# A change to a kernel

A Trainium2 kernel in raw Bass. Each change is traced through the code before it is run; then its result is given, and at the end why.

## The inputs

The reference program's inputs, by name, type and shape:

~~~text
L0_attn_x: float32 [32, 512, 256]
L0_attn_Wq: float32 [256, 256]
L0_attn_bq: float32 [256]
L0_attn_Wk: float32 [256, 256]
L0_attn_bk: float32 [256]
L0_attn_Wv: float32 [256, 256]
L0_attn_bv: float32 [256]
L0_attn_Wp: float32 [256, 256]
L0_attn_bp: float32 [256]
L0_attn_Wo: float32 [256, 256]
L0_attn_bo: float32 [256]
L0_attn_u: float32 [1, 16, 1, 16]
L0_attn_v: float32 [1, 16, 1, 16]
L0_ffn_gate_w: float32 [256, 8]
L0_ffn_w1: float32 [8, 256, 1024]
L0_ffn_w2: float32 [8, 1024, 256]
~~~

## The kernel

This version passes the check below. Parts that the changes do not touch are left out, as marked.

~~~python
from contextlib import ExitStack
import numpy as np
import concourse.bass as bass
from concourse import mybir
ALU = mybir.AluOpType
ACT = mybir.ActivationFunctionType
F32 = mybir.dt.float32
F32R = mybir.dt.float32r
BF16 = mybir.dt.bfloat16
AX_X = mybir.AxisListType.X
P = 128
D = 256
DC = D // P
B = 32
S = 512
TT = S // P
H = 16
# ... lines 18 to 23 stand in the diff
CAP = 2 * S // NE
HALF = B // 2
GB = 4
# ... lines 27 to 30 left out
def wait(eng, sem, value):
    if isinstance(value, int) and value <= 0:
        return
    eng.wait_ge(sem, value)
def wait_alone(eng, sem, value):
    wait(eng, sem, value)
    if not isinstance(value, int):
        eng.nop(nofuse=True)
# ... lines 39 to 50 left out
    def sb(self, name, shape, dt=F32):
        return self.ctx.enter_context(self.nc.sbuf_tensor(f"{self.phase}_{name}", shape, dt))
    def ps(self, name, shape):
        return self.ctx.enter_context(self.nc.psum_tensor(f"{self.phase}_{name}", shape, F32))
    def sem(self, name):
        return self.ctx.enter_context(self.nc.semaphore(f"{self.phase}_{name}"))
def shape_constants():
    pos = np.arange(S, dtype=np.float32)
    idx = np.arange(D // 2, dtype=np.float32)
    inv = (np.float32(1.0) / np.float32(10000.0) ** (np.float32(2.0) * idx / np.float32(D))).astype(np.float32)
    ang = (pos[:, None] * inv[None, :]).astype(np.float32)
    sinusoid = np.ascontiguousarray(np.concatenate([np.sin(ang), np.cos(ang)], axis=-1).astype(np.float32).T)
    ident = np.eye(P, dtype=np.float32)
    spread = np.zeros((P, P), np.float32)
    for q in range(4):
# ... lines 66 to 75 stand in the diff
        m = Memory(nc, ctx, "norm")
        ident = m.sb("ident", [P, P])
        gw = m.sb("gw", [P, DC, NE])
        gws = m.sb("gws", [P, 2, DC, NE], F32R)
        xin = m.sb("xin", [P, 2, TT, D])
        xn = m.sb("xn", [P, 2, TT, D])
# ... lines 82 to 89 left out
        const_in = m.sem("const_in")
# ... lines 91 to 102 left out
        stored = [m.sem(f"stored{s}") for s in range(2)]
        with nc.Block() as block:
# ... lines 105 to 159 left out
            def _(act):
                act.wait_ge(split, 1)
                def keep_scores(b, s):
                    act.wait_ge(scored, b + 1)
                    act.activation(gate[:, bass.ds(b, 1)], gp[:, s:s + 1, 0:TT * NE].rearrange("p o (t e) -> p o t e", e=NE),
                                   ACT.Copy).then_inc(kept, 1)
                def body(i):
                    for s in range(2):
# ... lines 168 to 179 stand in the diff
                pe.wait_ge(const_in, 32)
                pe.wait_ge(split, 3)
                def scores(b, s):
                    pe.wait_ge(low, b + 1)
                    wait(pe, kept, b - 1)
                    for t in range(TT):
                        for k, (w, a) in enumerate(SPLITS):
# ... lines 187 to 210 left out
        inv = m.sb("inv", [P, B * TT])
        probs = m.sb("probs", [P, B, TT, NE])
        by_tile = m.sb("by_tile", [P, TT, B, NE])
        rows = m.sb("rows", [P, 2, S])
# ... lines 215 to 219 left out
        slot = m.sb("slot", [P, 2, S])
# ... lines 221 to 223 left out
        const_in = m.sem("const_in")
# ... lines 225 to 227 left out
        row = m.sem("row")
# ... lines 229 to 231 left out
        stored = m.sem("stored")
# ... lines 233 to 304 left out
def gather_phase(nc, slots_d, slot_t, xn_d, xin_d):
    with ExitStack() as ctx:
# ... lines 307 to 313 left out
        const_in = m.sem("const_in")
# ... lines 315 to 321 left out
        stored = [m.sem(f"stored{s}") for s in range(2)]
# ... lines 323 to 327 left out
        with nc.Block() as block:
# ... lines 329 to 388 left out
            def _(pe):
                def body(i):
                    for s in range(2):
# ... lines 392 to 396 left out
                        for k in range(4):
# ... lines 398 to 403 left out
                            ins.then_inc(gathered, 1)
                first_apart(pe, B // 2, body)
def attention_phase(nc, w, consts, xt_d, xs_d, att_d):
# ... lines 407 to 409 left out
    NX = 4
    HEADS = B * H
    UNITS = B * NQ
    with ExitStack() as ctx:
# ... lines 414 to 438 stand in the diff
        val = m.sb("val", [P, TT, H, 32])
        xo = m.sb("xo", [P, 2, TT, S + 1])
# ... lines 441 to 449 stand in the diff
        op = m.ps("op", [P, S])
        mp = m.ps("mp", [P, S])
        const_in = m.sem("const_in")
        set_up = m.sem("set_up")
        set_hi = m.sem("set_hi")
        p_full = m.sem("p_full")
        p_hi = m.sem("p_hi")
        p_lo = m.sem("p_lo")
        ones_set = m.sem("ones_set")
        edge_set = m.sem("edge_set")
        xt_in = m.sem("xt_in")
        q_full = m.sem("q_full")
        q_high = m.sem("q_high")
        q_low = m.sem("q_low")
        k_full = m.sem("k_full")
        k_high = m.sem("k_high")
        k_low = m.sem("k_low")
        v_full = m.sem("v_full")
        v_staged = m.sem("v_staged")
        v_ready = m.sem("v_ready")
        qv_ready = m.sem("qv_ready")
        qu_ready = m.sem("qu_ready")
        x_full = m.sem("x_full")
# ... lines 473 to 475 left out
        s_full = m.sem("s_full")
# ... lines 477 to 481 left out
        o_full = m.sem("o_full")
        o_out = m.sem("o_out")
# ... lines 484 to 494 stand in the diff
                sp.dma_start(ident[:, :], ident_d).then_inc(const_in, 16)
# ... lines 496 to 516 stand in the diff
                def write_x(b, k):
                    slot, turn = k % NX, b * NQ + k // NX
                    wait_alone(sp, x_out, (b * H + k) * 2 + 2)
                    wait_alone(sp, x_shifted[slot], turn * 16)
                    sp.dma_start(xs_d[slot].rearrange("(t p c) -> p t c", t=TT, c=S + 1), xo[:, k % 2]).then_inc(x_written[slot], 16)
                def read_x(b, k):
                    slot, turn = k % NX, b * NQ + k // NX
                    wait_alone(sp, x_written[slot], (turn + 1) * 16)
# ... lines 525 to 538 stand in the diff
                write_x(0, 2)
                read_x(0, 1)
                def body(b):
                    first = isinstance(b, int) and b == 0
                    last = isinstance(b, int) and b == B - 1
                    for k in range(H):
                        if not (last and k + LEAD >= H):
                            write_x(b, k + LEAD)
                        if not (last and k + LEAD - 1 >= H):
# ... lines 548 to 561 stand in the diff
                wait_alone(pool, ones_set, 1)
# ... lines 563 to 580 stand in the diff
                    pool.tensor_copy(val[:, :, :, 0:HD], vst[:, :, :].rearrange("p t (h v) -> p t h v", h=H)).then_inc(v_ready, 1)
# ... lines 582 to 631 stand in the diff
                        act.wait_ge(x_written[(k - 2) % NX], (b * NQ + (k - 2) // NX + 1) * 16)
                    for half in range(2):
                        act.wait_ge(x_full, n * 2 + half + 1)
                        act.activation(xo[:, k % 2, 2 * half:2 * half + 2, 1:S + 1], xp[:, :, :], ACT.Copy).then_inc(x_out, 1)
# ... lines 636 to 647 stand in the diff
                    first = isinstance(b, int) and b == 0
                    last = isinstance(b, int) and b == B - 1
# ... lines 650 to 660 stand in the diff
                            x_evacuate(b, k + LEAD)
                        for t in range(TT):
                            act.wait_ge(max_ready, n + 1)
                            act.activation(shared[:, k % 4, t], shared[:, k % 4, t], ACT.Exp, bias=nm[:, k % 4, t:t + 1],
# ... lines 665 to 668 left out
            def _(dve):
                dve.wait_ge(const_in, 16 * CONST_LOADS)
# ... lines 671 to 701 stand in the diff
                    dve.tensor_tensor(vst[:, 2 * half:2 * half + 2], mp[:, :].rearrange("p (t n) -> p t n", t=2),
                                      bv[:, :].unsqueeze(1).to_broadcast([P, 2, D]), ALU.add).then_inc(v_staged, 1)
                def add(b, k, t):
                    n = b * H + k
# ... lines 706 to 708 left out
                    wait_alone(dve, s_full, n * TT + t + 1)
                    dve.tensor_tensor_reduce(out=shared[:, k % 4, t], in0=sp_[:, t % 2], in1=shifted[:, k % NX, t], scale=1.0,
                                             scalar=NEG, op0=ALU.add, op1=ALU.max,
                                             accum_out=mx[:, k % 4, t:t + 1]).then_inc(added, 1)
                def t_evacuate(b, k, t):
                    n = b * H + k
                    dve.wait_ge(t_full, n * TT + t + 1)
                    if t == 0:
                        wait(dve, o_full, n - 1)
                    dve.tensor_copy(pt[:, k % 2, t], tp[:, t % 2]).then_inc(t_out, 1)
# ... lines 719 to 728 stand in the diff
                    first = isinstance(b, int) and b == 0
                    last = isinstance(b, int) and b == B - 1
# ... lines 731 to 756 stand in the diff
                        t_evacuate(B, k - LAG, t)
                invert(B - 1, NQ - 1)
# ... lines 759 to 789 stand in the diff
                        for k, (wi, xi) in enumerate(SPLITS):
                            for c in range(DC):
                                ins = pe.matmul(mp[:, t * D:(t + 1) * D], xt[:, xi, c, tok:tok + P], wv[:, wi, c, :],
                                                start=(k == 0 and c == 0), stop=(k == 2 and c == DC - 1))
                    ins.then_inc(v_full, 1)
                def position(b, k, half):
                    n = b * H + k
                    if half == 0:
                        pe.wait_ge(qv_ready, n + 1)
# ... lines 799 to 818 stand in the diff
                    wait(pe, t_out, n * TT + c - 1)
                    for t in range(TT):
                        ins = pe.transpose(tp[:, c % 2, t * P:(t + 1) * P], shared[:, k % 4, t, c * P:(c + 1) * P], ident[:, :])
                    ins.then_inc(t_full, 1)
                def times_values(b, k):
                    n = b * H + k
                    pe.wait_ge(v_ready, b + (1 if k >= 0 else 0))
                    if k % QH == 0:
                        wait(pe, o_out, b * NQ + k // QH)
                    for c in range(TT):
                        pe.wait_ge(t_out, n * TT + c + 1)
                        for t in range(TT):
# ... lines 831 to 849 stand in the diff
                def body(b):
                    first = isinstance(b, int) and b == 0
# ... lines 852 to 872 stand in the diff
                                position(b, k + LEAD, t // 2)
                        if not (first and k < LAG):
                            times_values(b, k - LAG)
                ends_apart(pe, B, body)
                for k in range(LAG):
# ... lines 878 to 885 stand in the diff
        w1s = m.sb("w1s", [P, DC, F])
        w2s = m.sb("w2s", [P, FC, D])
        w1p = m.sb("w1p", [P, 2, DC, F], F32R)
        w2p = m.sb("w2p", [P, 2, FC, D], F32R)
        xf = m.sb("xf", [P, 2, DC, GB, CAP])
        xp = m.sb("xp", [P, 2, 2, DC, GB * CAP], F32R)
# ... lines 892 to 1043 left out
def combine_phase(nc, x, Wo, bo, slot_col_d, slot_d, prob_d, y_d, att_d, out):
    with ExitStack() as ctx:
        m = Memory(nc, ctx, "out")
        wo = m.sb("wo", [P, DC, D])
        bob = m.sb("bob", [P, D])
# ... lines 1049 to 1052 left out
        y = m.sb("y", [P, 2, NE, D])
        att = m.sb("att", [P, 2, DC, S])
        xi = m.sb("xi", [P, 2, TT, D])
# ... lines 1056 to 1062 stand in the diff
        b_in = [m.sem(f"b_in{s}") for s in range(2)]
        placed = m.sem("placed")
        a_full = m.sem("a_full")
        f_full = m.sem("f_full")
        a_out = m.sem("a_out")
        f_out = m.sem("f_out")
        biased = m.sem("biased")
        summed = m.sem("summed")
        stored = [m.sem(f"stored{s}") for s in range(2)]
        with nc.Block() as block:
# ... lines 1073 to 1087 left out
            def _(pool):
# ... lines 1089 to 1095 left out
                def body(i):
                    last = isinstance(i, int) and i == B // 2 - 1
                    for s in range(2):
                        b = i * 2 + s
                        if not (last and s):
                            load_rows(b + 1, 1 - s)
                        wait_alone(pool, b_in[s], (i + 1) * 48)
                        wait_alone(pool, a_out, (b - 1) * 2)
                        pool.tensor_tensor(xb[:, s], xi[:, s], bob[:, :].unsqueeze(1).to_broadcast([P, TT, D]), ALU.add).then_inc(biased, 1)
                ends_apart(pool, B // 2, body)
# ... lines 1106 to 1111 stand in the diff
                        dve.wait_ge(rows_in[s], (i + 1) * 32)
                        wait(dve, f_full, (b - 1) * 2)
# ... lines 1114 to 1130 stand in the diff
                    act.wait_ge(summed, (b + 1) * 2)
                    act.dma_start(out[bass.ds(b, 1)].rearrange("o (t p) d -> p (o t) d", p=P), res[:, s]).then_inc(stored[s], 16)
                def body(i):
                    for s in range(2):
                        b = i * 2 + s
                        wait(act, summed, (b - 1) * 2)
                        for k in range(2):
                            act.wait_ge(f_full, b * 2 + k + 1)
                            act.activation(ffn[:, s, 2 * k:2 * k + 2], fp[:, 2 * s + k], ACT.Copy).then_inc(f_out, 1)
# ... lines 1140 to 1143 left out
                for s in range(2):
                    act.wait_ge(stored[s], B // 2 * 16)
            @block.tensor
            def _(pe):
                pe.wait_ge(const_in, 48)
                def body(i):
# ... lines 1150 to 1161 stand in the diff
                        for k in range(2):
                            for t in range(2):
                                tok = (2 * k + t) * P
                                for e in range(NE):
                                    ins = pe.matmul(fp[:, 2 * s + k, t], back[:, s, e, tok:tok + P], y[:, s, e], start=(e == 0), stop=(e == NE - 1))
                            ins.then_inc(f_full, 1)
# ... lines 1168 to 1210 left out
~~~

## The check

Each version is built for the chip and then run in the instruction-level simulator with its race detector on. The run must end, and the outputs must be finite and agree with the reference within bounds. A version can fail by a data race, a semaphore race, a deadlock, NaN or inf, wrong values, a read of memory that it has not written, or a refusal by the build. The simulator fills memory that was never written with NaN and refuses most reads of bytes that still belong to an earlier tile. The race detector takes semaphore waits and drains, with what follows from them, as order. Queue order serves between TensorE's matmuls and transposes, except in the row-tile case below; on another engine it does not order a compute instruction's write after an earlier compute instruction's read, whatever the distance. It also counts as data races, when nothing orders them, two engines on one PSUM bank and 32-partition quadrant, reads included; two matmuls from different row tiles of one tiling mode into one bank and quadrant; and two Pool instructions in which different Q7 cores both read or both write the same 16 partitions, the cores being counted from each operand's start partition. A wait on an engine's compute instruction covers its earlier compute instructions. Most reads of SBUF or PSUM bytes last written under another tensor's name are refused, padding included.

## Change 1, to the kernel above

~~~diff
--- before.py
+++ after.py
@@ -18,6 +18,10 @@
 HD = D // H
 NQ = 4
 QH = H // NQ
+PH = 2
+NP = H // PH
+PR = PH * HD
+COPIES = P // PR
 NE = 8
 F = 1024
 FC = F // P
@@ -66,10 +70,11 @@
         spread[32 * q + HD, 32 * q:32 * q + 32] = 1.0
     slots = np.tile(np.arange(CAP, dtype=np.float32), (P, 1))
     slot_col = np.arange(P, dtype=np.float32).reshape(P, 1)
-    keep = np.zeros((P, QH), np.float32)
-    for hh in range(QH):
-        for part in range(2):
-            keep[64 * part + HD * hh:64 * part + HD * (hh + 1), hh] = 1.0
+    keep = np.zeros((P, PH), np.float32)
+    for hh in range(PH):
+        for copy in range(COPIES):
+            row = copy * PH * HD + HD * hh
+            keep[row:row + HD, hh] = 1.0
     return sinusoid, ident, spread, slots, slot_col, keep
 def norm_phase(nc, x, gate_w, ident_d, xn_d, xt_d, gate):
     with ExitStack() as ctx:
@@ -168,12 +173,13 @@
                         b = i * 2 + s
                         act.wait_ge(aggr, (b + 1) * TT)
                         act.activation(sd[:, s], mv[:, s, :, 1], ACT.Sqrt, bias=eps[:, :]).then_inc(root, 1)
-                        if not (isinstance(i, int) and b == 0):
-                            keep_scores(b - 1, 1 - s)
                         act.wait_ge(turned, b + 1)
                         wait(act, stored[s], i * 32)
                         act.activation(xts[:, s, 0], tp[:, s], ACT.Copy).then_inc(high, 1)
+                        if not (isinstance(i, int) and i == 0):
+                            keep_scores(b - 2, s)
                 first_apart(act, B // 2, body)
+                keep_scores(B - 2, 0)
                 keep_scores(B - 1, 1)
             @block.tensor
             def _(pe):
@@ -414,25 +420,25 @@
         m = Memory(nc, ctx, "att")
         ident = m.sb("ident", [P, P])
         spread = m.sb("spread", [P, P])
-        keep = m.sb("keep", [P, QH])
-        bias_u = m.sb("bias_u", [P, NQ])
-        bias_v = m.sb("bias_v", [P, NQ])
-        bias_k = m.sb("bias_k", [P, NQ])
-        bias_p = m.sb("bias_p", [P, NQ])
-        raw = m.sb("raw", [P, 3, NQ])
+        keep = m.sb("keep", [P, PH])
+        bias_u = m.sb("bias_u", [P, NP])
+        bias_v = m.sb("bias_v", [P, NP])
+        bias_k = m.sb("bias_k", [P, NP])
+        bias_p = m.sb("bias_p", [P, NP])
+        raw = m.sb("raw", [P, 3, NP])
         bv = m.sb("bv", [P, D])
-        wq = m.sb("wq", [P, 2, DC, NQ, P], F32R)
-        wk = m.sb("wk", [P, 2, DC, NQ, P], F32R)
+        wq = m.sb("wq", [P, 2, DC, NP, P], F32R)
+        wk = m.sb("wk", [P, 2, DC, NP, P], F32R)
         wv = m.sb("wv", [P, 2, DC, D], F32R)
-        pos = m.sb("pos", [P, 2, NQ, S], F32R)
+        pos = m.sb("pos", [P, NP, S], F32R)
         shared = m.sb("shared", [P, 4, TT, S])
         shifted = m.sb("shifted", [P, NX, TT, S])
-        wst = shared[:, 0:3, :, :].rearrange("p k t s -> p k (t s)")
+        wst = shared[:, :, 0, :].rearrange("p k (c n) -> p k c n", c=DC)
         sinus = shifted[:, 0].rearrange("p t s -> p (t s)")[:, 0:DC * S].rearrange("p (c s) -> p c s", c=DC)
-        wpd = shifted[:, 1].rearrange("p t s -> p (t s)")[:, 0:DC * NQ * P].rearrange("p (c q n) -> p c q n", c=DC, q=NQ)
+        wpd = shifted[:, 1].rearrange("p t s -> p (t s)")[:, 0:DC * NP * P].rearrange("p (c q n) -> p c q n", c=DC, q=NP)
         xt = m.sb("xt", [P, 2, DC, S], F32R)
         qd = m.sb("qd", [P, 2, 2, S], F32R)
-        kd = m.sb("kd", [P, 2, 2, S], F32R)
+        kd = m.sb("kd", [P, 4, S], F32R)
         qu = m.sb("qu", [P, QH, S], F32R)
         qv = m.sb("qv", [P, QH, S], F32R)
         vst = m.sb("vst", [P, TT, D])
@@ -441,9 +447,8 @@
         mx = m.sb("mx", [P, 4, TT])
         nm = m.sb("nm", [P, 4, TT])
         pt = m.sb("pt", [P, 2, TT, S])
-        osb = m.sb("osb", [P, 2, S])
-        inv = m.sb("inv", [P, S])
-        on = m.sb("on", [P, 2, QH, P])
+        osb = m.sb("osb", [P, S])
+        on = m.sb("on", [P, QH, P])
         xp = m.ps("xp", [P, 2, S])
         sp_ = m.ps("sp", [P, 2, S])
         tp = m.ps("tp", [P, 2, S])
@@ -484,11 +489,13 @@
         r_full = m.sem("r_full")
         r_out = m.sem("r_out")
         o_scaled = m.sem("o_scaled")
-        o_stored = [m.sem(f"o_stored{k}") for k in range(2)]
-        def doubled(weight):
-            return weight.rearrange("(c p) (q n) -> p c q n", p=P, q=NQ)
+        o_stored = m.sem("o_stored")
         def columns(vector):
-            return vector.rearrange("(q n) -> n q", q=NQ)
+            return vector.rearrange("(q n) -> n q", q=NP)
+        def copies(weight):
+            return weight.rearrange("p (q n) -> p q n", q=NP).unsqueeze(2).to_broadcast([P, NP, COPIES, PR])
+        def of_copies(tile):
+            return tile.rearrange("p q (r n) -> p q r n", r=COPIES)
         with nc.Block() as block:
             @block.sync
             def _(sp):
@@ -496,21 +503,13 @@
                 sp.dma_start(spread[:, :], spread_d).then_inc(const_in, 16)
                 sp.dma_start(keep[:, :], keep_d).then_inc(const_in, 16)
                 sp.dma_start(sinus, sin_d.rearrange("(c p) t -> p c t", p=P)).then_inc(const_in, 16)
-                for half in range(2):
-                    rows = slice(64 * half, 64 * half + 64)
-                    for c in range(DC):
-                        at = slice(c * P, (c + 1) * P)
-                        for dst, name in ((wst[:, 0], "Wq"), (wst[:, 1], "Wk")):
-                            to = dst[:, 0:DC * NQ * P].rearrange("p (c q n) -> p c q n", c=DC, q=NQ)
-                            sp.dma_start(to[:, c, :, rows], w[name][at].rearrange("p (q n) -> p q n", q=NQ)).then_inc(const_in, 16)
-                        sp.dma_start(wpd[:, c, :, rows], w["Wp"][at].rearrange("p (q n) -> p q n", q=NQ)).then_inc(const_in, 16)
-                    sp.dma_start(raw[rows, 0], columns(w["bq"]), allow_slow_non_contiguous=True).then_inc(const_in, 16)
-                    sp.dma_start(raw[rows, 1], columns(w["u"]), allow_slow_non_contiguous=True).then_inc(const_in, 16)
-                    sp.dma_start(raw[rows, 2], columns(w["v"]), allow_slow_non_contiguous=True).then_inc(const_in, 16)
-                    sp.dma_start(bias_k[rows], columns(w["bk"]), allow_slow_non_contiguous=True).then_inc(const_in, 16)
-                    sp.dma_start(bias_p[rows], columns(w["bp"]), allow_slow_non_contiguous=True).then_inc(const_in, 16)
-                sp.dma_start(wst[:, 2, 0:DC * D].rearrange("p (c n) -> p c n", c=DC),
-                             w["Wv"].rearrange("(c p) n -> p c n", p=P)).then_inc(const_in, 16)
+                for k, name in enumerate(("Wq", "Wk", "Wv", "Wp")):
+                    sp.dma_start(wst[:, k], w[name].rearrange("(c p) n -> p c n", p=P)).then_inc(const_in, 16)
+                for copy in range(COPIES):
+                    rows = slice(PR * copy, PR * (copy + 1))
+                    for to, name in ((raw[rows, 0], "bq"), (raw[rows, 1], "u"), (raw[rows, 2], "v"),
+                                     (bias_k[rows], "bk"), (bias_p[rows], "bp")):
+                        sp.dma_start(to, columns(w[name]), allow_slow_non_contiguous=True).then_inc(const_in, 16)
                 sp.dma_start(bv[:, :], w["bv"].partition_broadcast(P)).then_inc(const_in, 16)
                 def load_xt(b):
                     sp.dma_start(xt[:, :, :, :].bitcast(F32), xt_d[bass.ds(b, 1)].rearrange("o p k c t -> p (o k) c t")).then_inc(xt_in, 16)
@@ -525,14 +524,13 @@
                     wait_alone(sp, added, (b * H + k - NX + 1) * TT)
                     sp.dma_start(shifted[:, slot], xs_d[slot][S:S + S * S].rearrange("(t p c) -> p t c", t=TT, c=S)).then_inc(x_shifted[slot], 16)
                 def store_o(b, q):
-                    u = b * NQ + q
-                    wait_alone(sp, o_scaled, u + 1)
+                    wait_alone(sp, o_scaled, b * NQ + q + 1)
                     for t in range(TT):
                         dst = att_d[bass.ds(b + q // NQ, 1)].rearrange("o (q h v) t -> (o q) v h t", q=NQ, h=QH)
-                        sp.dma_start(dst[q % NQ, :, :, t * P:(t + 1) * P], on[32 * t:32 * t + HD, q % 2]).then_inc(o_stored[q % 2], 16)
+                        sp.dma_start(dst[q % NQ, :, :, t * P:(t + 1) * P], on[32 * t:32 * t + HD]).then_inc(o_stored, 16)
                 load_xt(0)
-                wait_alone(sp, p_lo, NQ)
-                wait_alone(sp, set_up, 4)
+                sp.wait_ge(p_lo, 2 * NP)
+                sp.wait_ge(set_up, SET_UP)
                 write_x(0, 0)
                 write_x(0, 1)
                 read_x(0, 0)
@@ -548,14 +546,13 @@
                             read_x(b, k + LEAD - 1)
                         if k % QH == 0 and not (first and k < 2 * QH):
                             store_o(b, k // QH - 2)
-                        if k == 2 * QH + 1 and not last:
-                            wait_alone(sp, k_full, b * NQ + NQ)
+                        if k == 10 and not last:
+                            wait_alone(sp, k_full, b * NP + NP)
                             load_xt(b + 1)
                 ends_apart(sp, B, body)
                 store_o(B - 1, NQ - 2)
                 store_o(B - 1, NQ - 1)
-                for k in range(2):
-                    wait_alone(sp, o_stored[k], UNITS // 2 * TT * 16)
+                sp.wait_ge(o_stored, UNITS * TT * 16)
             @block.gpsimd
             def _(pool):
                 pool.memset(val[:, :, :, :], 0.0).then_inc(ones_set, 1)
@@ -563,18 +560,18 @@
                 pool.memset(val[:, :, :, HD:HD + 1], 1.0).then_inc(ones_set, 1)
                 pool.memset(xo[:, :, :, 0:1], 0.0).then_inc(edge_set, 1)
                 wait_alone(pool, const_in, 16 * CONST_LOADS)
-                def keep_head(dst, src, h):
-                    return pool.tensor_scalar(dst[:, h], src.bitcast(F32), keep[:, h:h + 1], None, ALU.mult)
-                def heads_v(b, q):
-                    u = b * NQ + q
-                    wait_alone(pool, q_low, u * 2 + 2)
-                    for h in range(QH):
-                        wait_alone(pool, x_full, ((u - 1) * QH + h + 1) * 2)
-                        keep_head(qv, qd[:, q % 2, 1], h).then_inc(qv_ready, 1)
-                def head_u(b, q, h):
-                    u = b * NQ + q
-                    wait_alone(pool, s_full, ((u - 1) * QH + h + 1) * TT)
-                    keep_head(qu, qd[:, q % 2, 0], h).then_inc(qu_ready, 1)
+                def keep_head(dst, src, h, slot):
+                    return pool.tensor_scalar(dst[:, slot], src.bitcast(F32), keep[:, h:h + 1], None, ALU.mult)
+                def heads_v(b, p):
+                    v = b * NP + p
+                    wait_alone(pool, q_low, v * 2 + 2)
+                    for h in range(PH):
+                        wait_alone(pool, x_full, (v * PH + h - 3) * 2)
+                        keep_head(qv, qd[:, p % 2, 1], h, (p * PH + h) % 4).then_inc(qv_ready, 1)
+                def head_u(b, p, h):
+                    v = b * NP + p
+                    wait_alone(pool, s_full, (v * PH + h - 3) * TT)
+                    keep_head(qu, qd[:, p % 2, 0], h, (p * PH + h) % 4).then_inc(qu_ready, 1)
                 def values(b):
                     wait_alone(pool, v_staged, b * 2 + 2)
                     wait_alone(pool, o_full, b * H)
@@ -582,50 +579,51 @@
                 def scale_o(b, q):
                     u = b * NQ + q
                     wait_alone(pool, r_out, u + 1)
-                    wait_alone(pool, o_stored[q % 2], (u - q % 2) * (TT * 8))
-                    pool.tensor_tensor(on[:, q % 2], osb[:, q % 2].rearrange("p (h t) -> p h t", h=QH),
-                                       inv[:, :].rearrange("p (h t) -> p h t", h=QH), ALU.mult).then_inc(o_scaled, 1)
-                wait_alone(pool, ones_set, 2)
-                heads_v(0, 0)
-                for h in range(QH):
-                    head_u(0, 0, h)
+                    pool.tensor_tensor(on[:, :, :], osb[:, :].rearrange("p (h t) -> p h t", h=QH), on[:, :, :],
+                                       ALU.mult).then_inc(o_scaled, 1)
+                pool.wait_ge(ones_set, 2)
+                for p in range(2):
+                    heads_v(0, p)
+                    head_u(0, p, 0)
+                    head_u(0, p, 1)
                 def body(b):
                     first = isinstance(b, int) and b == 0
                     last = isinstance(b, int) and b == B - 1
-                    for q in range(NQ):
-                        ahead = not (last and q == NQ - 1)
+                    for p in range(NP):
+                        ahead = not (last and p + 2 >= NP)
                         if ahead:
-                            heads_v(b, q + 1)
-                            head_u(b, q + 1, 0)
-                        if q == 0:
+                            heads_v(b, p + 2)
+                            head_u(b, p + 2, 0)
+                        if p == 0:
                             values(b)
                         if ahead:
-                            for h in range(1, QH):
-                                head_u(b, q + 1, h)
-                        if not (first and q == 0):
-                            scale_o(b, q - 1)
+                            head_u(b, p + 2, 1)
+                        if p % 2 and not (first and p == 1):
+                            scale_o(b, p // 2 - 1)
                 ends_apart(pool, B, body)
                 scale_o(B - 1, NQ - 1)
             @block.scalar
             def _(act):
                 act.wait_ge(const_in, 16 * CONST_LOADS)
-                act.activation(wq[:, 0].rearrange("p c q n -> p (c q n)"), wst[:, 0, 0:DC * NQ * P], ACT.Copy).then_inc(set_hi, 1)
-                act.activation(wk[:, 0].rearrange("p c q n -> p (c q n)"), wst[:, 1, 0:DC * NQ * P], ACT.Copy).then_inc(set_hi, 1)
-                act.activation(wv[:, 0].rearrange("p c n -> p (c n)"), wst[:, 2, 0:DC * D], ACT.Copy).then_inc(set_hi, 1)
-                for q in range(NQ):
-                    act.wait_ge(p_full, q + 1)
-                    act.activation(pos[:, 0, q], mp[:, :], ACT.Identity, bias=bias_p[:, q:q + 1]).then_inc(p_hi, 1)
-                def q_highs(b, q):
-                    u = b * NQ + q
-                    act.wait_ge(q_full, u + 1)
-                    wait(act, qu_ready, (u - 1) * QH)
-                    act.activation(qd[:, q % 2, 0], mp[:, :], ACT.Identity, bias=bias_u[:, q % NQ:q % NQ + 1]).then_inc(q_high, 1)
-                    act.activation(qd[:, q % 2, 1], mp[:, :], ACT.Identity, bias=bias_v[:, q % NQ:q % NQ + 1]).then_inc(q_high, 1)
-                def k_highs(b, q):
-                    u = b * NQ + q
-                    act.wait_ge(k_full, u + 1)
-                    wait(act, s_full, (u - 1) * QH * TT)
-                    act.activation(kd[:, q % 2, 0], mp[:, :], ACT.Identity, bias=bias_k[:, q % NQ:q % NQ + 1]).then_inc(k_high, 1)
+                for c in range(DC):
+                    act.activation(of_copies(wq[:, 0, c]), copies(wst[:, 0, c]), ACT.Copy).then_inc(set_hi, 1)
+                    act.activation(of_copies(wk[:, 0, c]), copies(wst[:, 1, c]), ACT.Copy).then_inc(set_hi, 1)
+                    act.activation(of_copies(wpd[:, c]), copies(wst[:, 3, c]), ACT.Copy).then_inc(set_hi, 1)
+                act.activation(wv[:, 0], wst[:, 2], ACT.Copy).then_inc(set_hi, 1)
+                for p in range(NP):
+                    act.wait_ge(p_full, p + 1)
+                    act.activation(pos[:, p], mp[:, :], ACT.Identity, bias=bias_p[:, p:p + 1]).then_inc(p_hi, 1)
+                def q_highs(b, p):
+                    v = b * NP + p
+                    act.wait_ge(q_full, v + 1)
+                    wait(act, qu_ready, (v - 1) * PH)
+                    for k, bias in enumerate((bias_u, bias_v)):
+                        act.activation(qd[:, p % 2, k], mp[:, :], ACT.Identity, bias=bias[:, p % NP:p % NP + 1]).then_inc(q_high, 1)
+                def k_highs(b, p):
+                    v = b * NP + p
+                    act.wait_ge(k_full, v + 1)
+                    wait(act, s_full, (v - 3) * PH * TT)
+                    act.activation(kd[:, p % 4], mp[:, :], ACT.Identity, bias=bias_k[:, p % NP:p % NP + 1]).then_inc(k_high, 1)
                 def x_evacuate(b, k):
                     n = b * H + k
                     if not (isinstance(b, int) and b * H + k < 2):
@@ -636,12 +634,13 @@
                 def o_evacuate(b, q):
                     u = b * NQ + q
                     act.wait_ge(o_full, (u + 1) * QH)
-                    wait(act, o_scaled, u - 1)
-                    act.activation(osb[:, q % 2], op[:, :], ACT.Copy).then_inc(o_out, 1)
+                    wait(act, o_scaled, u)
+                    act.activation(osb[:, :], op[:, :], ACT.Copy).then_inc(o_out, 1)
                 act.wait_ge(set_up, 2)
                 act.wait_ge(edge_set, 1)
-                q_highs(0, 0)
-                k_highs(0, 0)
+                for p in range(2):
+                    q_highs(0, p)
+                    k_highs(0, p)
                 for k in range(LEAD):
                     x_evacuate(0, k)
                 def body(b):
@@ -650,11 +649,9 @@
                     for k in range(H):
                         q, hh = k // QH, k % QH
                         n = b * H + k
-                        ahead = not (last and q == NQ - 1)
-                        if hh == 0 and ahead:
-                            q_highs(b, q + 1)
-                        if hh == 1 and ahead:
-                            k_highs(b, q + 1)
+                        if k % 2 == 0 and not (last and k + 4 >= H):
+                            q_highs(b, k // 2 + 2)
+                            k_highs(b, k // 2 + 2)
                         if hh == 2 and not (first and q == 0):
                             o_evacuate(b, q - 1)
                         if not (last and k + LEAD >= H):
@@ -671,31 +668,30 @@
                 dve.tensor_tensor(bias_u[:, :], raw[:, 0], raw[:, 1], ALU.add).then_inc(set_up, 1)
                 dve.tensor_tensor(bias_v[:, :], raw[:, 0], raw[:, 2], ALU.add).then_inc(set_up, 1)
                 dve.wait_ge(set_up, 2)
-                dve.wait_ge(set_hi, 3)
-                dve.tensor_tensor(wq[:, 1].rearrange("p c q n -> p (c q n)"), wst[:, 0, 0:DC * NQ * P],
-                                  wq[:, 0].rearrange("p c q n -> p (c q n)").bitcast(F32), ALU.subtract)
-                dve.tensor_tensor(wk[:, 1].rearrange("p c q n -> p (c q n)"), wst[:, 1, 0:DC * NQ * P],
-                                  wk[:, 0].rearrange("p c q n -> p (c q n)").bitcast(F32), ALU.subtract).then_inc(set_up, 1)
-                dve.tensor_tensor(wv[:, 1].rearrange("p c n -> p (c n)"), wst[:, 2, 0:DC * D],
-                                  wv[:, 0].rearrange("p c n -> p (c n)").bitcast(F32), ALU.subtract).then_inc(set_up, 1)
-                dve.wait_ge(set_up, 4)
-                def less_high(out, psum, bias, rows=slice(0, P)):
-                    high_part, low_part = out
-                    return dve.scalar_tensor_tensor(low_part[rows], psum[rows], bias[rows], high_part[rows].bitcast(F32),
-                                                    ALU.add, ALU.subtract)
-                for q in range(NQ):
-                    dve.wait_ge(p_hi, q + 1)
-                    less_high((pos[:, 0, q], pos[:, 1, q]), mp, bias_p[:, q:q + 1]).then_inc(p_lo, 1)
-                def q_lows(b, q):
-                    u = b * NQ + q
-                    dve.wait_ge(q_high, u * 2 + 2)
+                dve.wait_ge(set_hi, 3 * DC + 1)
+                for c in range(DC):
+                    for k, weight in enumerate((wq, wk)):
+                        dve.tensor_tensor(of_copies(weight[:, 1, c]), copies(wst[:, k, c]), of_copies(weight[:, 0, c]).bitcast(F32),
+                                          ALU.subtract).then_inc(set_up, 1)
+                dve.tensor_tensor(wv[:, 1], wst[:, 2], wv[:, 0].bitcast(F32), ALU.subtract).then_inc(set_up, 1)
+                dve.wait_ge(set_up, SET_UP)
+                def to_low(part, bias, rows):
+                    return dve.scalar_tensor_tensor(part[rows], mp[rows], bias[rows], part[rows].bitcast(F32), ALU.add, ALU.subtract)
+                KEY_LOWS = (slice(PR, 2 * PR), slice(3 * PR, P))
+                QUERY_LOWS = slice(2 * PR, P)
+                for p in range(NP):
+                    dve.wait_ge(p_hi, p + 1)
+                    for rows in KEY_LOWS:
+                        to_low(pos[:, p], bias_p[:, p:p + 1], rows).then_inc(p_lo, 1)
+                def q_lows(b, p):
+                    v = b * NP + p
+                    dve.wait_ge(q_high, v * 2 + 2)
                     for k, bias in enumerate((bias_u, bias_v)):
-                        less_high((qd[:, q % 2, k], qd[:, q % 2, k]), mp, bias[:, q % NQ:q % NQ + 1],
-                                  slice(64, P)).then_inc(q_low, 1)
-                def k_lows(b, q):
-                    u = b * NQ + q
-                    dve.wait_ge(k_high, u + 1)
-                    less_high((kd[:, q % 2, 0], kd[:, q % 2, 1]), mp, bias_k[:, q % NQ:q % NQ + 1]).then_inc(k_low, 1)
+                        to_low(qd[:, p % 2, k], bias[:, p % NP:p % NP + 1], QUERY_LOWS).then_inc(q_low, 1)
+                def k_lows(b, p):
+                    dve.wait_ge(k_high, b * NP + p + 1)
+                    for rows in KEY_LOWS:
+                        to_low(kd[:, p % 4], bias_k[:, p % NP:p % NP + 1], rows).then_inc(k_low, 1)
                 def stage_v(b, half):
                     dve.wait_ge(v_full, b * 2 + half + 1)
                     wait(dve, v_ready, b)
@@ -719,10 +715,11 @@
                 def invert(b, q):
                     u = b * NQ + q
                     dve.wait_ge(r_full, u + 1)
-                    wait(dve, o_scaled, u)
-                    dve.reciprocal(inv[:, :], mp[:, :]).then_inc(r_out, 1)
-                q_lows(0, 0)
-                k_lows(0, 0)
+                    wait(dve, o_stored, u * (TT * 16))
+                    dve.reciprocal(on[:, :, :].rearrange("p h t -> p (h t)"), mp[:, :]).then_inc(r_out, 1)
+                for p in range(2):
+                    q_lows(0, p)
+                    k_lows(0, p)
                 stage_v(0, 0)
                 stage_v(0, 1)
                 def body(b):
@@ -731,26 +728,22 @@
                     for k in range(H):
                         q, hh = k // QH, k % QH
                         n = b * H + k
-                        ahead = not (last and q == NQ - 1)
+                        ahead = k % 2 == 0 and not (last and k + 4 >= H)
                         for t in range(TT):
                             add(b, k, t)
                             if t == 0 and ahead:
-                                if hh == 0:
-                                    q_lows(b, q + 1)
-                                if hh == 1:
-                                    k_lows(b, q + 1)
-                            if t == 0 and q == NQ - 1 and not last:
-                                if hh == 2:
-                                    stage_v(b + 1, 0)
-                                if hh == 3:
-                                    stage_v(b + 1, 1)
+                                q_lows(b, k // 2 + 2)
+                            if t == 0 and hh == 3 and not (first and q == 0):
+                                invert(b, q - 1)
+                            if t == 1 and ahead:
+                                k_lows(b, k // 2 + 2)
+                            if t == 1 and k in (H - 3, H - 1) and not last:
+                                stage_v(b + 1, (k - (H - 3)) // 2)
                             if t == TT - 1:
                                 dve.wait_ge(added, n * TT + TT)
                                 dve.tensor_scalar(nm[:, k % 4], mx[:, k % 4], -0.25, None, ALU.mult).then_inc(max_ready, 1)
                             if not (first and k < LAG):
                                 t_evacuate(b, k - LAG, t)
-                        if hh == 3 and not (first and q == 0):
-                            invert(b, q - 1)
                 ends_apart(dve, B, body)
                 for k in range(LAG):
                     for t in range(TT):
@@ -759,31 +752,32 @@
             @block.tensor
             def _(pe):
                 pe.wait_ge(const_in, 16 * CONST_LOADS)
-                for q in range(NQ):
-                    wait(pe, p_lo, q)
+                pe.wait_ge(set_hi, 3 * DC + 1)
+                for q in range(NP):
+                    wait(pe, p_lo, 2 * q)
                     for c in range(DC):
                         ins = pe.matmul(mp[:, :], wpd[:, c, q, :], sinus[:, c, :], start=(c == 0), stop=(c == DC - 1))
                     ins.then_inc(p_full, 1)
-                pe.wait_ge(set_up, 4)
-                pe.wait_ge(p_lo, NQ)
-                def project(weight, q, sem):
+                pe.wait_ge(set_up, SET_UP)
+                pe.wait_ge(p_lo, 2 * NP)
+                def project(weight, p, sem):
                     for k, (wi, xi) in enumerate(SPLITS):
                         for c in range(DC):
-                            ins = pe.matmul(mp[:, :], weight[:, wi, c, q % NQ, :], xt[:, xi, c, :],
+                            ins = pe.matmul(mp[:, :], weight[:, wi, c, p % NP, :], xt[:, xi, c, :],
                                             start=(k == 0 and c == 0), stop=(k == 2 and c == DC - 1))
                     ins.then_inc(sem, 1)
-                def project_q(b, q):
-                    u = b * NQ + q
-                    pe.wait_ge(xt_in, (b + 1 + q // NQ) * 16)
-                    wait(pe, k_low, u)
-                    wait(pe, r_out, u - 2)
-                    project(wq, q, q_full)
-                def project_k(b, q):
-                    u = b * NQ + q
-                    pe.wait_ge(q_low, u * 2 + 2)
-                    project(wk, q, k_full)
-                def project_v(b, half):
-                    pe.wait_ge(k_low, b * NQ + 1)
+                def project_q(b, p, after_r, after_v):
+                    pe.wait_ge(xt_in, (b + 1 + p // NP) * 16)
+                    wait(pe, k_low, (b * NP + p) * 2)
+                    wait(pe, r_out, after_r)
+                    wait(pe, v_staged, after_v)
+                    project(wq, p, q_full)
+                def project_k(b, p):
+                    pe.wait_ge(q_low, (b * NP + p + 1) * 2)
+                    project(wk, p, k_full)
+                def project_v(b, half, after_k, after_r):
+                    wait(pe, k_low, after_k)
+                    wait(pe, r_out, after_r)
                     wait(pe, v_staged, b * 2 + half)
                     for t in range(2):
                         tok = (2 * half + t) * P
@@ -799,20 +793,16 @@
                     wait(pe, x_out, n * 2 + half)
                     for t in range(2):
                         tok = (2 * half + t) * P
-                        for part in range(2):
-                            ins = pe.matmul(xp[:, t, :], qv[:, k % QH, tok:tok + P], pos[:, part, k // QH % NQ, :],
-                                            start=(part == 0), stop=(part == 1))
+                        ins = pe.matmul(xp[:, t, :], qv[:, k % 4, tok:tok + P], pos[:, k // PH % NP, :], start=True, stop=True)
                     ins.then_inc(x_full, 1)
                 def content(b, k, t):
                     n = b * H + k
                     if t == 0:
                         pe.wait_ge(qu_ready, n + 1)
-                        pe.wait_ge(k_low, b * NQ + k // QH + 1)
+                        pe.wait_ge(k_low, (b * NP + k // PH + 1) * 2)
                     wait(pe, added, n * TT + t - 1)
-                    for part in range(2):
-                        ins = pe.matmul(sp_[:, t % 2, :], qu[:, k % QH, t * P:(t + 1) * P], kd[:, k // QH % 2, part, :],
-                                        start=(part == 0), stop=(part == 1))
-                    ins.then_inc(s_full, 1)
+                    pe.matmul(sp_[:, t % 2, :], qu[:, k % 4, t * P:(t + 1) * P], kd[:, k // PH % 4, :],
+                              start=True, stop=True).then_inc(s_full, 1)
                 def turn(b, k, c):
                     n = b * H + k
                     pe.wait_ge(exp_done, (n + 1) * TT)
@@ -831,19 +821,17 @@
                             ins = pe.matmul(op[32 * t:32 * t + 32, k % QH * P:(k % QH + 1) * P], val[:, c, k % H, :],
                                             pt[:, k % 2, c, t * P:(t + 1) * P], start=(c == 0), stop=(c == TT - 1))
                     ins.then_inc(o_full, 1)
-                def spread_sums(b, q, after_k, after_v):
+                def spread_sums(b, q, after_k):
                     u = b * NQ + q
                     pe.wait_ge(o_out, u + 1)
-                    pe.wait_ge(k_low, after_k)
-                    if after_v is not None:
-                        pe.wait_ge(v_staged, after_v)
+                    wait(pe, k_low, after_k)
                     wait(pe, r_out, u)
-                    pe.matmul(mp[:, :], spread[:, :], osb[:, q % 2, :], start=True, stop=True).then_inc(r_full, 1)
-                project_q(0, 0)
-                project_k(0, 0)
-                project_v(0, 0)
-                project_v(0, 1)
-                pe.wait_ge(v_staged, 2)
+                    pe.matmul(mp[:, :], spread[:, :], osb[:, :], start=True, stop=True).then_inc(r_full, 1)
+                for p in range(2):
+                    project_q(0, p, 0, 0)
+                    project_k(0, p)
+                project_v(0, 0, 4, 0)
+                project_v(0, 1, 4, 0)
                 for k in range(LEAD):
                     position(0, k, 0)
                     position(0, k, 1)
@@ -852,21 +840,18 @@
                     last = isinstance(b, int) and b == B - 1
                     for k in range(H):
                         q, hh = k // QH, k % QH
-                        ahead = not (last and q == NQ - 1)
-                        if hh == 0 and ahead:
-                            project_q(b, q + 1)
-                        if hh == 1 and ahead:
-                            project_k(b, q + 1)
-                        if q == NQ - 1 and not last:
-                            if hh == 2:
-                                project_v(b + 1, 0)
-                            if hh == 3:
-                                project_v(b + 1, 1)
+                        ahead = k % 2 == 0 and not (last and k + 4 >= H)
+                        pairs = B * NP if last and k + 3 >= H else b * NP + k // 2 + 3
+                        if ahead:
+                            project_q(b, k // 2 + 2, b * NQ + k // 4 - 1, b * 2 + 2 + (k == H - 2))
+                        if hh == 3 and not (first and q == 0):
+                            spread_sums(b, q - 1, pairs * 2)
                         for t in range(TT):
                             content(b, k, t)
-                            if t == 1 and hh == 3 and not (first and q == 0):
-                                spread_sums(b, q - 1, b * NQ + q + (2 if ahead else 1),
-                                            (b + 2) * 2 if q == NQ - 1 and not last else None)
+                            if t == 1 and ahead:
+                                project_k(b, k // 2 + 2)
+                            if t == 1 and k in (H - 3, H - 1) and not last:
+                                project_v(b + 1, (k - (H - 3)) // 2, pairs * 2, b * NQ + k // 4)
                             if not (first and k < LAG):
                                 turn(b, k - LAG, t)
                             if t % 2 and not (last and k + LEAD >= H):
@@ -878,8 +863,9 @@
                     for t in range(TT):
                         turn(B, k - LAG, t)
                     times_values(B, k - LAG)
-                spread_sums(B - 1, NQ - 1, UNITS, None)
-CONST_LOADS = 4 + 2 * (3 * DC + 5) + 2
+                spread_sums(B - 1, NQ - 1, B * NP * 2)
+CONST_LOADS = 4 + 4 + COPIES * 5 + 1
+SET_UP = 2 + 2 * DC + 1
 def ffn_phase(nc, w1, w2, xin_d, y_d):
     with ExitStack() as ctx:
         m = Memory(nc, ctx, "ffn")
@@ -1056,7 +1042,7 @@
         xb = m.sb("xb", [P, 2, TT, D])
         ffn = m.sb("ffn", [P, 2, TT, D], BF16)
         res = m.sb("res", [P, 2, TT, D])
-        ap = m.ps("ap", [P, 2, 2, D])
+        ap = m.ps("ap", [P, 2, 2, 2, D])
         fp = m.ps("fp", [P, 4, 2, D])
         const_in = m.sem("const_in")
         rows_in = [m.sem(f"rows_in{s}") for s in range(2)]
@@ -1106,6 +1092,17 @@
             @block.vector
             def _(dve):
                 dve.wait_ge(const_in, 48)
+                def finish(b, s, turn):
+                    dve.wait_ge(biased, b + 1)
+                    wait(dve, stored[s], turn * 16)
+                    for k in range(2):
+                        dve.wait_ge(a_full, b * 2 + k + 1)
+                        dve.tensor_tensor(res[:, s, 2 * k:2 * k + 2], ap[:, s, k], xb[:, s, 2 * k:2 * k + 2], ALU.add).then_inc(a_out, 1)
+                    dve.wait_ge(a_out, b * 2 + 2)
+                    for k in range(2):
+                        dve.wait_ge(f_out, b * 2 + k + 1)
+                        dve.tensor_tensor(res[:, s, 2 * k:2 * k + 2], res[:, s, 2 * k:2 * k + 2],
+                                          ffn[:, s, 2 * k:2 * k + 2], ALU.add).then_inc(summed, 1)
                 def body(i):
                     for s in range(2):
                         b = i * 2 + s
@@ -1114,17 +1111,10 @@
                         for e in range(NE):
                             dve.scalar_tensor_tensor(back[:, s, e], srow[:, s, e], slot_col[:, 0:1], prow[:, s, e],
                                                      ALU.is_equal, ALU.mult).then_inc(placed, 1)
-                        dve.wait_ge(biased, b + 1)
-                        wait(dve, stored[s], i * 16)
-                        for k in range(2):
-                            dve.wait_ge(a_full, b * 2 + k + 1)
-                            dve.tensor_tensor(res[:, s, 2 * k:2 * k + 2], ap[:, k], xb[:, s, 2 * k:2 * k + 2], ALU.add).then_inc(a_out, 1)
-                        dve.wait_ge(a_out, b * 2 + 2)
-                        for k in range(2):
-                            dve.wait_ge(f_out, b * 2 + k + 1)
-                            dve.tensor_tensor(res[:, s, 2 * k:2 * k + 2], res[:, s, 2 * k:2 * k + 2],
-                                              ffn[:, s, 2 * k:2 * k + 2], ALU.add).then_inc(summed, 1)
+                        if not (isinstance(i, int) and b == 0):
+                            finish(b - 1, 1 - s, i + s - 1)
                 first_apart(dve, B // 2, body)
+                finish(B - 1, 1, B // 2 - 1)
             @block.scalar
             def _(act):
                 def store(b, s):
@@ -1150,12 +1140,12 @@
                     for s in range(2):
                         b = i * 2 + s
                         pe.wait_ge(b_in[s], (i + 1) * 48)
-                        wait(pe, a_out, b * 2)
+                        wait(pe, a_out, (b - 1) * 2)
                         for k in range(2):
                             for t in range(2):
                                 tok = (2 * k + t) * P
                                 for c in range(DC):
-                                    ins = pe.matmul(ap[:, k, t], att[:, s, c, tok:tok + P], wo[:, c], start=(c == 0), stop=(c == DC - 1))
+                                    ins = pe.matmul(ap[:, s, k, t], att[:, s, c, tok:tok + P], wo[:, c], start=(c == 0), stop=(c == DC - 1))
                             ins.then_inc(a_full, 1)
                         wait(pe, f_out, (b - 1) * 2)
                         pe.wait_ge(placed, (b + 1) * NE)
~~~

### Trace

1. Hunks in order.
   - Constants: PH=2, NP=8, PR=32, COPIES=4. `keep` becomes [P, 2].
   - Norm: `keep_scores` moves later and lags by two.
   - Attention tiles: weights by NP; `pos` and `kd` hold high and low parts in one row set; `osb` and `on` are single; `inv` is gone; `wst` aliases `shared`.
   - Semaphores: `o_stored` becomes one.
   - Loads: whole weights plus four bias copies.
   - SP: `store_o`, set-up waits, `load_xt` at k==10.
   - Pool: heads by pair, and `scale_o` works in place.
   - ACT: replicating copies, `q_highs`/`k_highs` by pair.
   - DVE: `to_low` on quadrants, `invert` at t==0.
   - PE: single matmuls; projection waits `after_r`, `after_v`, `after_k`.
   - CONST_LOADS is redefined and SET_UP is added.
   - Combine: `ap` doubled, `finish` one batch late.

2. Norm. Could `scores` wait for a copy that ACT reaches too late? `scores(b)` waits `kept >= b - 1`, the copy of b-2. ACT issues it in trip b after `high`, and it needs only `scored >= b - 1`. The tail adds B-2 and B-1, so B copies in all. The remaining PE order is left out; nothing printed contradicts it.

3. Set-up counts. Loads: ident, spread, keep, sinus = 4; weights = 4; copies 4*5 = 20; bv = 1; total 29. CONST_LOADS = 4+4+20+1 = 29. `set_hi`: 3 per c for 2 c, plus wv = 7 = `3 * DC + 1`. `set_up`: 2 + 4 + 1 = 7 = SET_UP. `p_lo`: 2 per pair, 16 = `2 * NP`. Each agrees. `wpd` is written by ACT before PE passes `set_hi` 7. It holds 2*8*128 = 2048 elements, exactly one `shifted` slot.

4. Does the packing give the right product? Query rows 0-63 are high and 64-127 low. Key rows 0-31 and 64-95 are high, 32-63 and 96-127 low. The four quadrants give hi*hi, hi*lo, lo*hi and lo*lo over PR=32 rows. `keep` picks 16 rows of each copy, so one head survives. The `to_low` operands all start in the same partition (32, 96 or 64), and only one input is PSUM, which the Trainium skill's PSUM page allows VectorE. The values hold.

5. Ring slots. `qv` head n uses slot n%4 and waits `x_full >= (n-3)*2`, so position n-4 is complete. `qu` waits `s_full >= (n-3)*4`, content n-4 complete. `kd` pair v waits `(v-3)*8`, so pair v-4 is complete. `qd` pair v waits `qu_ready >= (v-1)*2`, pair v-2 consumed, and `heads_v` precedes `head_u` on Pool. No reuse is early.

6. `on` and `osb`. `invert(u)` waits `o_stored >= u*64`; the stores of unit u-1 followed its `o_scaled`. `scale_o` reads `on` after `r_out >= u+1`. `o_evacuate(u)` waits `o_scaled >= u`. SP issues `store_o` of unit 0 at k=8, and `invert` of unit 1 comes at k=11, so that wait can be met.

7. Bank `mp` is shared by projections, staging and sums, so every wait is worked out by hand. `r_out` is incremented only by the reciprocal in `invert`, so unit u brings it to u+1. `invert(u)` needs `r_full >= u+1`, which only `spread_sums(u)` supplies. With `hh == 3`, for b=0: k=3 is skipped, k=7 gives unit 0 (r_out 1), k=11 unit 1 (r_out 2), k=15 unit 2 (r_out 3). For general b the counts after k=3, 7, 11, 15 are 4b, 4b+1, 4b+2, 4b+3.

8. `project_q` gets `b * NQ + k // 4 - 1`. At b=0, k=8 that is 1, produced at k=7; k=12 wants 2, produced at k=11; k=14 wants 2. At batch b, k=0 it wants 4b-1, produced at k=15 of b-1. All can be met. Its `after_v` is 2b+2, and 2b+3 at k=14, which covers the half projected at k=13.

9. `project_v` is called at k=13 and k=15 under `if t == 1 and k in (H - 3, H - 1) and not last`, with `b * NQ + k // 4`. At k=15 this is 4b+3, and `spread_sums(b, 2)` was issued earlier in that same k, so it can be met. At k=13, 13//4 = 3, so it is also 4b+3. For b=0 that makes `wait(pe, r_out, 3)`, while only units 0 and 1 have been summed.

10. Can anything else supply the third increment? `invert(0, 2)` is on DVE at k=15, t=0, and waits `r_full >= 3`. That comes from PE's `spread_sums(0, 2)` at k=15, which stands after the blocked `project_v` at k=13, t=1 in PE's own instruction stream. The wait is on PE's queue, in program order. The old code had no `r_out` wait in `project_v`; the new argument adds it. `B` is 32, so batch 0 is not last and the call is made. The helper skips only values of 0 or less, and 3 passes through. The cycle is PE k=13, then r_out 3, then DVE `invert`, then r_full 3, then PE k=15.

11. Does the run get that far? Through k=12, PE projects pair 8 at k=12, which waits `xt_in >= 32`. SP loads it at k=10 after `k_full >= 8`, and pair 7 is projected at k=10, t=1. `k_low` at k=13 wants `pairs * 2` = (6+3)*2 = 18, and nine pairs are projected. DVE's `k_lows` and ACT's `k_highs` at even k wait on PE's `project_k` at t==1, which itself waits only on `q_low` from DVE's t==0. No earlier block appears. At k=13, ACT, DVE, Pool and SP drain their ready work and stop behind PE.

12. Combine, briefly. `ap` is 2*2*2*256*4 = 8192 bytes, 4 banks; `fp` is another 4; 8 in all. `finish(b-1)` runs after `placed` of b, and PE's projection of b waits `a_out >= (b-1)*2`, which is `finish(b-2)`. Slot s is reused safely. DVE's two adds into `res` are separated by the `a_out` wait.

13. Weighing. No race, space or value fault stands out ahead of it. The wait at k=13 of the first batch asks for an increment that needs a later PE instruction, whatever the timing. The expected end is a hang in the attention phase, certain on every schedule.

Verdict before the run: it deadlocks (chance of passing: 3 in 100).

### Result

The version deadlocked.

~~~text
DeadlockException: Deadlock detected!
simulate(): machine quiescent with 12 timeline(s) still parked — deadlock:
  Core 0: PE waits for DVE, DVE waits for PE.
  The program has branches, so an instruction said to be still to come may never run.
  Core 0: PE is stuck at I-5973 (EventSemaphore, just before kernel.py:786): att_r_out (Sem176) is 2 and must be >= 3. DVE I-3811 (Reciprocal, kernel.py:719) would add 1, but comes 33 instructions after I-3764, where DVE is stuck; 9 more instructions would add to it.
  Core 0: DVE is stuck at I-3764 (EventSemaphore, just before kernel.py:698): att_v_full (Sem152) is 2 and must be >= 3. PE I-5985 (Matmult, kernel.py:786) would add 1, but comes 12 instructions after I-5973, where PE is stuck; 3 more instructions would add to it.
  Core 0: ACT is stuck at I-2599 (Activation, kernel.py:633): att_
~~~

## Trying a fix

Steps 9 and 10 found it: PE is parked with `att_r_out` at 2, needing 3, while DVE waits for `att_v_full` 3 ahead of its Reciprocal. At k=13 the count must be 4b+2; at k=15, 4b+3 stays right.

~~~diff
--- before.py
+++ after.py
@@ -852,5 +852,5 @@
                                 project_k(b, k // 2 + 2)
                             if t == 1 and k in (H - 3, H - 1) and not last:
-                                project_v(b + 1, (k - (H - 3)) // 2, pairs * 2, b * NQ + k // 4)
+                                project_v(b + 1, (k - (H - 3)) // 2, pairs * 2, b * NQ + (k + 1) // 4 - 1)
                             if not (first and k < LAG):
                                 turn(b, k - LAG, t)
~~~

The new count is 4b+2 at k=13 and 4b+3 at k=15, exactly the sums issued before each call, so PE goes on and `mp` is still read out before it is rewritten. `project_q` at k=12 already waits for 4b+2. No tile grows. The remaining risk is a fault the hang hid: the single `on` and `osb` across batches, the loop's end, or the combine phase, whose store and load lines are left out. Chance of passing: 85 in 100.

The patched version passed the check.

The patched version ends, and its outputs agree with the reference, without a race or refusal in the simulator; it was not run on a chip. The patch cures the fault and gives up nothing of the change. The run does not test the new count at k=13 alone, because `project_q` at k=12 already waits for 4b+2. The printed code shows no second place to mend.

## Why change 1 failed

The rule comes from the code: a wait must not need an increment, on whatever engine, that depends on a later instruction of the waiting engine.

Before the change `project_v` needed no `r_out` wait. Both calls preceded the sum issued in the same head group (at k=15, t=1), and `project_q` at `hh == 0` had waited for the sum before that. A chip would hang as well (not run), since the Trainium skill's page "Debugging Trainium Hangs" names unsatisfiable semaphore waits as a cause.

The trace in hindsight. The forecast was right. Step 9 decided it with the value 3 at k=13 against two summed units, and step 10 closed the cycle.

Step 10's loop through `invert` is real. The message shows DVE parked earlier, at the `v_full` wait of `stage_v`, which step 11 covers only as engines that "stop behind PE".

Step 2 rests partly on left-out PE lines, as it says. The patched version keeps everything else in the change, and the check found no fault in it.

To carry over. When a change adds a semaphore wait, raises its count or moves it, tabulate the count that can be reached at each call, for each loop index. Check that the increment asked for does not depend on a later instruction of the waiting engine.
